# Deeper weight and leaky buffers, longer PE lag, and a smaller mask ring in the attention pipeline

A Trainium2 kernel in raw Bass, reviewed for correctness before it was run.

## The reference

~~~python
import numpy as np
import jax
import jax.numpy as jnp
def _softmax(x, axis=-1):
    return jax.nn.softmax(x, axis=axis)
def _gelu(x):
    return jax.nn.gelu(x, approximate=True)
def _silu(x):
    return jax.nn.silu(x)
def _sigmoid(x):
    return jax.nn.sigmoid(x)
def _layernorm(x, axis=-1, eps=1e-05):
    m = jnp.mean(x, axis=axis, keepdims=True)
    v = jnp.var(x, axis=axis, keepdims=True)
    return (x - m) / jnp.sqrt(v + eps)
def _scatter_add(tgt, idx, src, axis=0):
    return tgt.at[idx].add(src)
def _segment_sum(src, seg, n):
    return jax.ops.segment_sum(src, seg, n)
kernel_name = 'mk_adj_resnorm_d1_adj_r2_fb9445'
def setup_inputs(seed: int=0):
    np.random.seed(seed)
    _w = jnp.asarray
    def _rec_inputs():
        import jax
        import jax.numpy as jnp
        _gk = jax.random.key(seed)
        x = -9.806e-05 + 1 * jax.random.normal(jax.random.fold_in(_gk, 1), (4096, 64), jnp.float32)
        _w = (1.0 + jnp.arange(4096, dtype=jnp.float32)) ** (-0.5)
        _w = _w / _w.mean()
        _pij = jnp.clip(0.000488281 * _w[:, None] * _w[None, :], 0.0, 1.0)
        _a = jax.random.uniform(jax.random.fold_in(_gk, 2), (4096, 4096)) < _pij
        adj = _a.astype(jnp.int32)
        return (x, adj)
    x, adj = _rec_inputs()
    def _L0_gnn_setup():
        import jax, jax.numpy as jnp
        import numpy as np
        ALPHA = 0.2
        NEG_BIG = -9000000000000000.0
        key = jax.random.key(seed)
        k1, k2, k3, k4, k5 = jax.random.split(key, 5)
        N, M, F_in, F_out = (4096, 4096, 64, 64)
        item_embs = jax.random.normal(k1, (N, F_in), dtype=jnp.float32)
        entity_embs = jax.random.normal(k2, (M, F_in), dtype=jnp.float32)
        adj = jax.random.randint(k3, (N, M), 0, 2, dtype=jnp.int32)
        W = jax.random.normal(k4, (F_in, F_out), dtype=jnp.float32)
        a = jax.random.normal(k5, (2 * F_out, 1), dtype=jnp.float32)
        return {'item_embs': item_embs, 'entity_embs': entity_embs, 'adj': adj, 'W': W, 'a': a}
    _L0_gnn_all = _L0_gnn_setup()
    _L0_gnn_in = {k: v for k, v in _L0_gnn_all.items() if k in ('entity_embs', 'W', 'a')}
    del _L0_gnn_all
    return {'x': x, 'adj': adj, 'L0_gnn_entity_embs': _L0_gnn_in['entity_embs'], 'L0_gnn_W': _L0_gnn_in['W'], 'L0_gnn_a': _L0_gnn_in['a']}
def reference(x, adj, L0_gnn_entity_embs, L0_gnn_W, L0_gnn_a):
    import jax
    import jax.numpy as jnp
    def _L0_gnn_ref(item_embs, entity_embs, adj, W, a):
        import jax, jax.numpy as jnp
        import numpy as np
        ALPHA = 0.2
        NEG_BIG = -9000000000000000.0
        F_out = W.shape[1]
        Wh = item_embs @ W
        We = entity_embs @ W
        a1 = a[:F_out, 0]
        a2 = a[F_out:, 0]
        scores = (Wh @ a1)[:, None] + (We @ a2)[None, :]
        e = jnp.where(scores > 0, scores, ALPHA * scores)
        e = jnp.where(adj > 0, e, NEG_BIG)
        attention = jax.nn.softmax(e, axis=1)
        entity_emb_weighted = attention @ entity_embs
        h_prime = entity_emb_weighted + item_embs
        return jax.nn.elu(h_prime)
    x = _layernorm(x + _L0_gnn_ref(x, L0_gnn_entity_embs, adj, L0_gnn_W, L0_gnn_a), axis=-1)
    return x
_drawn_inputs = setup_inputs
def setup_inputs(seed=0):
    import zlib
    import numpy as np
    out = dict(_drawn_inputs(seed))
    spreads = {}
    factors = {}
    for name, (base, spread) in spreads.items():
        noise = np.random.default_rng([zlib.crc32(name.encode()), seed]).standard_normal(out[name].shape)
        drawn = base * np.exp(spread * noise) if base else spread * noise
        out[name] = jnp.asarray(drawn.astype(out[name].dtype))
    for name, factor in factors.items():
        out[name] = (out[name] * factor).astype(out[name].dtype)
    return out
~~~

## The kernel before

This version passed the check below.

~~~python
import numpy as np
import concourse.bass as bass
from concourse import mybir
from contextlib import ExitStack
P = 128
N, M, F = 4096, 4096, 64
SIZES = (4, 8, 8, 7, 5)
T = max(SIZES)
NG = len(SIZES)
TILE0 = [sum(SIZES[:g]) for g in range(NG)]
NT = N // P
NB = M // P
H = M // 2
HB = NB // 2
HALVES = [(g, f, t) for g in range(NG) for f in range(2) for t in range(SIZES[g])]
RING = 28
AHEAD = 4
SLOTS = 4
PARTS = 6
SUM_BLOCKS = 7
ACT_FIRST, ACT_LAST = 5, 3
LAG = 4
FA = F + 1
ALPHA = 0.2
BIG = 8192.0
EPS = 1e-5
def attention_layernorm(nc, x, adj, ent_blocks, turned_in, weights_in, out):
    fp32, bf16, i32 = mybir.dt.float32, mybir.dt.bfloat16, mybir.dt.int32
    ALU, ACT, AX = mybir.AluOpType, mybir.ActivationFunctionType, mybir.AxisListType
    def rows(a, g):
        part = a[P * TILE0[g]:P * (TILE0[g] + SIZES[g]), :]
        return part.rearrange("(p t) m -> p t m", p=P)
    ctx = ExitStack()
    with ctx:
        def sb(name, shape, dt):
            return ctx.enter_context(nc.sbuf_tensor(name, shape, dt))
        def sem(name):
            return ctx.enter_context(nc.semaphore(name))
        mask = sb("mask", [P, RING, H], bf16)
        qn = sb("qn", [P, M], bf16)
        found = sb("found", [P, H], bf16)
        pb = sb("pb", [P, N], fp32)
        ent_sb = sb("ent_sb", [P, NB, FA], fp32)
        x_sb = sb("x_sb", [P, T, F], fp32)
        leaky = sb("leaky", [P, SLOTS, P * T], fp32)
        wts = sb("wts", [P, SLOTS, P * T], fp32)
        diag = sb("diag", [P, 2, T, P], bf16)
        ident = sb("ident", [P, P], bf16)
        w_sb = sb("w_sb", [F, 2 * F + 2], fp32)
        a_rep = sb("a_rep", [F, 2, P], fp32)
        wa_rep = sb("wa_rep", [P, 2, P], fp32)
        wa2_row = sb("wa2_row", [P, F], fp32)
        onesf = sb("onesf", [P, P], fp32)
        identf = sb("identf", [P, P], fp32)
        acc_sb = sb("acc_sb", [FA, P * T], fp32)
        qcol = sb("qcol", [P, NB], fp32)
        q_hi = sb("q_hi", [P, NB], fp32)
        q_lo = sb("q_lo", [P, NB], fp32)
        pcol = sb("pcol", [P, NT], fp32)
        qm = sb("qm", [P, 2], fp32)
        qg = sb("qg", [P, 2], fp32)
        margin = sb("margin", [P, 1], fp32)
        qabs = sb("qabs", [P, 1], fp32)
        qrange = sb("qrange", [P, 1], fp32)
        qmin_neg = sb("qmin_neg", [P, 1], fp32)
        qmin = sb("qmin", [P, 1], fp32)
        qinv = sb("qinv", [P, 1], fp32)
        qoff = sb("qoff", [P, 1], fp32)
        top = sb("top", [P, 2, NT], fp32)
        empty = sb("empty", [P, NT], fp32)
        st = sb("st", [P, 4, T], fp32)
        ent_sum = sb("ent_sum", [P, FA], fp32)
        h = sb("h", [P, T, FA], fp32)
        e = sb("e", [P, T, F], fp32)
        y = sb("y", [P, T, F], fp32)
        total = sb("total", [P, T], fp32)
        minus1 = sb("minus1", [P, T], fp32)
        mean = sb("mean", [P, T], fp32)
        var = sb("var", [P, T], fp32)
        rstd = sb("rstd", [P, T], fp32)
        mhalf = sb("mhalf", [P, T], fp32)
        y_out = sb("y_out", [P, T, F], fp32)
        ent_wa2 = wts[:, 0:2, :].rearrange("p s (b f) -> p (s b) f", f=F)
        turned = mask[:, RING - 4:RING, :].rearrange("p t m -> p (t m)").bitcast(fp32)
        X = [ctx.enter_context(nc.psum_tensor(f"X{i}", [P, P * T], fp32)) for i in range(3)]
        acc = [ctx.enter_context(nc.psum_tensor(f"acc{i}", [P, 512], fp32)) for i in range(2)]
        bank = [X[i][:, 512 * k:512 * k + 512] for i in range(3) for k in range(2)] + [a[:, :] for a in acc]
        w_in = sem("w_in")
        cols_in = [sem(f"cols_in{k}") for k in range(2)]
        ent_in = sem("ent_in")
        adj_in = [sem(f"adj_in{i}") for i in range(AHEAD)]
        x_in = sem("x_in")
        out_done = sem("out_done")
        ident_done = sem("ident_done")
        const_done = sem("const_done")
        wa_zero = sem("wa_zero")
        wa_mm = sem("wa_mm")
        wa_done = sem("wa_done")
        rep_done = sem("rep_done")
        qcol_step = sem("qcol_step")
        qmax_done = sem("qmax_done")
        q_all = sem("q_all")
        q_step = sem("q_step")
        q_parts = sem("q_parts")
        scale_done = sem("scale_done")
        q_mm = sem("q_mm")
        p_mm = sem("p_mm")
        q_lo_rows = sem("q_lo_rows")
        q_hi_rows = sem("q_hi_rows")
        p_rows = sem("p_rows")
        pcol_mm = sem("pcol_mm")
        pcol_done = sem("pcol_done")
        sum_mm = sem("sum_mm")
        sum_done = sem("sum_done")
        top_done = sem("top_done")
        mask_done = sem("mask_done")
        act_mask_done = sem("act_mask_done")
        st_step = sem("st_step")
        diag_done = sem("diag_done")
        x_done = sem("x_done")
        leaky_done = sem("leaky_done")
        leaky_last_done = sem("leaky_last_done")
        z_done = sem("z_done")
        w_done = sem("w_done")
        w_used = sem("w_used")
        acc_free = sem("acc_free")
        sums_done = sem("sums_done")
        sums_free = sem("sums_free")
        ep_step = sem("ep_step")
        att_done = sem("att_done")
        elu_step = sem("elu_step")
        elu_done = sem("elu_done")
        y_done = sem("y_done")
        last_step = sem("last_step")
        last_att_done = sem("last_att_done")
        last_elu_done = sem("last_elu_done")
        last_var_done = sem("last_var_done")
        last_rstd_done = sem("last_rstd_done")
        last_done = sem("last_done")
        block = ctx.enter_context(nc.Block())
        SUMS = LAG + 3
        passes = []
        for g in range(NG):
            passes += [(g, b) for b in range(SUMS)] + [(g - 1, None)] * (g > 0) + [(g, b) for b in range(SUMS, NB)]
        passes.append((NG - 1, None))
        place = {at: n for n, at in enumerate(passes)}
        def slot(g, b):
            return X[place[g, b] % len(X)]
        def searched(g, b):
            return 0 if g + 1 == NG else -(-(b + 1) * 2 * SIZES[g + 1] // NB)
        qneg = top[:, 0, 0:NB]
        def sums_at(t):
            return slice(512 * (t // 4) + FA * (t % 4), 512 * (t // 4) + FA * (t % 4) + FA)
        def cols(g):
            return P * SIZES[g]
        def acc_parts(g):
            return [(a, min(512, cols(g) - 512 * a)) for a in range(-(-cols(g) // 512))]
        def by_act(n):
            g = HALVES[n][0]
            return n >= ACT_FIRST if g == 0 else n % 2 == 1 if g == 1 else n % 4 == 3 if g <= ACT_LAST else False
        def masks_of(act_ones, n):
            return sum(by_act(m) == act_ones for m in range(n + 1))
        def mask_made(engine, n):
            engine.wait_ge(act_mask_done if by_act(n) else mask_done, masks_of(by_act(n), n))
        def blocks_before(n):
            g, f, _ = HALVES[n]
            return NB * g + HB * (f + 1)
        def halves_before(g):
            return 2 * TILE0[g]
        @block.sync
        def _(sp):
            sp.dma_start(w_sb[:, :], weights_in).then_inc(w_in, 16)
            sp.dma_start(ent_sb[:, :, 0:F], ent_blocks).then_inc(ent_in, 16)
            for k in range(2):
                sp.dma_start(turned[:, H * k:H * k + H], turned_in[:, H * k:H * k + H]).then_inc(cols_in[k], 16)
            sp.dma_start(x_sb[:, 0:SIZES[0], :], rows(x, 0)).then_inc(x_in, 16)
            for g in range(NG):
                if g < NG - 1:
                    sp.wait_ge(y_done, g + 1)
                else:
                    sp.wait_ge(last_done, 1)
                sp.dma_start(rows(out, g), y_out[:, 0:SIZES[g], :]).then_inc(out_done, 16)
                if g + 1 < NG:
                    sp.dma_start(x_sb[:, 0:SIZES[g + 1], :], rows(x, g + 1)).then_inc(x_in, 16)
            sp.wait_ge(out_done, 16 * NG)
        @block.gpsimd
        def _(pool):
            pool.memset(ident[:, :], 0.0).then_inc(ident_done, 1)
            pool.memset(identf[:, :], 0.0).then_inc(ident_done, 1)
            pool.memset(minus1[:, :], -1.0).then_inc(ident_done, 1)
            pool.wait_ge(ident_done, 3)
            pool.affine_select(out=identf[:, :], in_=identf[:, :], compare_op=ALU.not_equal, fill=1.0,
                               base=0, pattern=[[-1, P]], channel_multiplier=1).then_inc(ident_done, 1)
            pool.affine_select(out=ident[:, :], in_=ident[:, :], compare_op=ALU.not_equal, fill=1.0,
                               base=0, pattern=[[-1, P]], channel_multiplier=1).then_inc(ident_done, 1)
            def load(n):
                g, f, t = HALVES[n]
                if n == RING - 4:
                    pool.wait_ge(pcol_mm, 2)
                if n >= RING and (n == RING or blocks_before(n - RING) != blocks_before(n - RING - 1)):
                    pool.wait_ge(x_done, blocks_before(n - RING))
                if n >= AHEAD:
                    mask_made(pool, n - AHEAD)
                pool.dma_start(mask[:, n % RING, :], rows(adj, g)[:, t, H * f:H * f + H]).then_inc(adj_in[n % AHEAD], 16)
            chained = [0]
            def chain(ins):
                chained[0] += 1
                ins.then_inc(ep_step, 1)
                pool.wait_ge(ep_step, chained[0])
            def add_up(total, src, n):
                width = F // 2
                while width:
                    to = e[:, 0:n, 0:width] if width > 1 else total[:, 0:n].unsqueeze(2)
                    chain(pool.tensor_tensor(to, src[:, 0:n, 0:width], src[:, 0:n, width:2 * width], ALU.add))
                    src, width = e, width // 2
            def finish(g, part):
                n = SIZES[g]
                y_g, e_g, x_gr = y[:, 0:n, :], e[:, 0:n, :], x_sb[:, 0:n, :]
                small = lambda a: a[:, 0:n]
                spread = lambda a: a[:, 0:n].unsqueeze(2).to_broadcast([P, n, F])
                if part == 0:
                    h_g, none = h[:, 0:n, 0:F], empty[:, TILE0[g]:TILE0[g] + n]
                    pool.wait_ge(diag_done, g + 1)
                    pool.wait_ge(sum_done, 1)
                    chain(pool.tensor_tensor(e_g, ent_sum[:, 0:F].unsqueeze(1).to_broadcast([P, n, F]),
                                             none.unsqueeze(2).to_broadcast([P, n, F]), ALU.mult))
                    chain(pool.tensor_scalar(small(total), none, float(M), 0.0, ALU.mult, ALU.add))
                    pool.wait_ge(sums_free, g + 1)
                    chain(pool.tensor_tensor(small(total).unsqueeze(2), small(total).unsqueeze(2), h[:, 0:n, F:FA], ALU.add))
                    chain(pool.tensor_tensor(h_g, h_g, e_g, ALU.add))
                    pool.wait_ge(x_in, 16 * (g + 1))
                    chain(pool.tensor_tensor(small(total), small(total), small(minus1), ALU.pow))
                    chain(pool.tensor_tensor(y_g, h_g, spread(total), ALU.mult))
                    pool.tensor_tensor(y_g, y_g, x_gr, ALU.add).then_inc(att_done, 1)
                elif part == 1:
                    pool.wait_ge(elu_done, g + 1)
                    chain(pool.tensor_tensor(y_g, y_g, e_g, ALU.add))
                    chain(pool.tensor_tensor(y_g, y_g, x_gr, ALU.add))
                elif part == 2:
                    add_up(mean, y, n)
                    chain(pool.tensor_scalar(small(mean), small(mean), 1.0 / F, 0.0, ALU.mult, ALU.add))
                elif part == 3:
                    chain(pool.tensor_tensor(y_g, y_g, spread(mean), ALU.subtract))
                    chain(pool.tensor_tensor(e_g, y_g, y_g, ALU.mult))
                elif part == 4:
                    add_up(var, e, n)
                    chain(pool.tensor_scalar(small(var), small(var), 1.0 / F, EPS, ALU.mult, ALU.add))
                    chain(pool.tensor_tensor(small(rstd), small(var), small(mhalf), ALU.pow))
                else:
                    if g >= 1:
                        pool.wait_ge(out_done, 16 * g)
                    pool.tensor_tensor(y_out[:, 0:n, :], y_g, spread(rstd), ALU.mult).then_inc(y_done, 1)
            pool.wait_ge(w_in, 16)
            pool.wait_ge(ent_in, 16)
            for n in range(AHEAD):
                load(n)
            pool.wait_ge(qmax_done, 2)
            pool.partition_all_reduce(qg[:, :], qm[:, :], P, bass.bass_isa.ReduceOp.max).then_inc(q_all, 1)
            parts = []
            for g in range(NG - 1):
                first = halves_before(g + 2) + searched(g + 1, SUMS) - 1 + AHEAD if g + 2 < NG else len(HALVES)
                parts += [(first + (part and part + 1), g, part) for part in range(PARTS)]
            for n in range(AHEAD, len(HALVES)):
                load(n)
                while parts[0][0] == n:
                    finish(*parts.pop(0)[1:])
            for _, g, part in parts:
                finish(g, part)
            n = SIZES[NG - 1]
            pool.wait_ge(last_var_done, 1)
            pool.tensor_tensor(rstd[:, 0:n], var[:, 0:n], mhalf[:, 0:n], ALU.pow).then_inc(last_rstd_done, 1)
        @block.scalar
        def _(act):
            act.wait_ge(const_done, 2)
            act.activation(rstd[:, :], mhalf[:, :], ACT.Exp)
            act.wait_ge(scale_done, 1)
            for c in range(4, 8):
                act.wait_ge(q_mm, c + 1)
                act.activation(qn[:, 512 * c:512 * c + 512], bank[c], ACT.Identity, bias=qoff[:, :],
                               scale=qinv[:, :]).then_inc(q_hi_rows, 1)
            for c in range(8):
                act.wait_ge(p_mm, c + 1)
                act.activation(pb[:, 512 * c:512 * c + 512], bank[c], ACT.Copy,
                               scale=1 - ALPHA).then_inc(p_rows, 1)
            act.wait_ge(p_rows, 8)
            act.wait_ge(q_parts, 1)
            def signs(n):
                part = mask[:, n % RING, :]
                act.wait_ge(adj_in[n % AHEAD], 16 * (n // AHEAD + 1))
                act.activation(part, part, ACT.Sign).then_inc(act_mask_done, 1)
            def weights(g, b):
                part = wts[:, b % SLOTS, 0:cols(g)]
                act.wait_ge(z_done, NB * g + b + 1)
                act.activation(part, part, ACT.Exp, bias=q_lo[:, b:b + 1]).then_inc(w_done, 1)
            def relus(g, b):
                act.activation(leaky[:, b % SLOTS, 0:cols(g)], pb[:, P * TILE0[g]:P * TILE0[g] + cols(g)], ACT.Relu,
                               bias=q_hi[:, b:b + 1]).then_inc(leaky_done, 1)
            def elu(g):
                y_g, e_g = y[:, 0:SIZES[g], :], e[:, 0:SIZES[g], :]
                act.wait_ge(att_done, g + 1)
                act.activation(e_g, y_g, ACT.Relu, scale=-1.0).then_inc(elu_step, 1)
                act.wait_ge(elu_step, 2 * g + 1)
                act.activation(e_g, e_g, ACT.Exp, scale=-1.0).then_inc(elu_step, 1)
                act.activation(y_g, y_g, ACT.Relu)
                act.wait_ge(elu_step, 2 * g + 2)
                act.activation(e_g, e_g, ACT.Copy, bias=-1.0).then_inc(elu_done, 1)
            def take_acc(g):
                act.wait_ge(w_used, NB * g + NB)
                if g:
                    act.wait_ge(sums_done, g)
                for a, n in acc_parts(g):
                    ins = act.activation(acc_sb[:, 512 * a:512 * a + n], acc[a][0:FA, 0:n], ACT.Copy)
                ins.then_inc(acc_free, 1)
            def take_sums(g):
                act.wait_ge(sums_done, g + 1)
                for k in range(0, SIZES[g], 4):
                    n = min(4, SIZES[g] - k)
                    ins = act.activation(h[:, k:k + n, :].rearrange("p t f -> p (t f)"),
                                         slot(g, None)[:, 128 * k:128 * k + FA * n], ACT.Copy)
                ins.then_inc(sums_free, 1)
            for n in range(halves_before(1)):
                if by_act(n):
                    signs(n)
            for g in range(NG):
                for b in range(NB):
                    if g and b == SLOTS:
                        take_acc(g - 1)
                    if g and b == 2 * SLOTS:
                        take_sums(g - 1)
                    if g and b == 4 * SLOTS:
                        elu(g - 1)
                    for n in range(searched(g, b - 1), searched(g, b)):
                        if by_act(halves_before(g + 1) + n):
                            signs(halves_before(g + 1) + n)
                    if b >= SLOTS:
                        weights(g, b - SLOTS)
                    elif g:
                        weights(g - 1, NB + b - SLOTS)
                    if g < NG - 1:
                        relus(g, b)
            for b in range(NB - SLOTS, NB):
                weights(NG - 1, b)
            take_acc(NG - 1)
            act.wait_ge(last_att_done, 1)
            e_last = e[:, 0:SIZES[NG - 1], :]
            act.activation(e_last, e_last, ACT.Exp).then_inc(last_elu_done, 1)
        @block.vector
        def _(dve):
            def clamp(n):
                part = mask[:, n % RING, :]
                dve.wait_ge(adj_in[n % AHEAD], 16 * (n // AHEAD + 1))
                dve.tensor_scalar(part, part, 1.0, 0.0, ALU.min, ALU.max).then_inc(mask_done, 1)
            dve.memset(onesf[:, :], 1.0).then_inc(const_done, 1)
            dve.memset(mhalf[:, :], -0.5).then_inc(const_done, 1)
            dve.memset(wa_rep[:, :, :], 0.0).then_inc(wa_zero, 1)
            dve.memset(ent_sb[:, :, F:FA], 1.0).then_inc(const_done, 1)
            dve.wait_ge(const_done, 1)
            dve.wait_ge(w_in, 16)
            dve.tensor_tensor(a_rep[:, :, :], onesf[0:F, :].unsqueeze(1).to_broadcast([F, 2, P]),
                              w_sb[:, 2 * F:2 * F + 2].unsqueeze(2).to_broadcast([F, 2, P]), ALU.mult).then_inc(rep_done, 1)
            dve.wait_ge(wa_mm, 1)
            dve.wait_ge(wa_zero, 1)
            dve.tensor_copy(wa_rep[0:F, 0, :], bank[0][0:F, P:2 * P]).then_inc(wa_done, 1)
            dve.tensor_copy(wa_rep[F:2 * F, 1, :], bank[0][F:2 * F, 0:P]).then_inc(wa_done, 1)
            dve.tensor_copy(wa2_row[:, :], bank[0][:, 2 * P:2 * P + F]).then_inc(wa_done, 1)
            dve.wait_ge(wa_done, 3)
            dve.wait_ge(ent_in, 16)
            dve.tensor_tensor(ent_wa2[:, :, :], ent_sb[:, :, 0:F], wa2_row[:, :].unsqueeze(1).to_broadcast([P, NB, F]),
                              ALU.mult).then_inc(qcol_step, 1)
            dve.wait_ge(qcol_step, 1)
            dve.tensor_reduce(qcol[:, :], ent_wa2[:, :, :], AX.X, ALU.add).then_inc(qcol_step, 1)
            dve.wait_ge(qcol_step, 2)
            dve.tensor_reduce(qm[:, 0:1], qcol[:, :], AX.X, ALU.max).then_inc(qmax_done, 1)
            dve.tensor_scalar(qneg, qcol[:, :], -1.0, None, ALU.mult).then_inc(q_step, 1)
            dve.wait_ge(q_step, 1)
            dve.tensor_reduce(qm[:, 1:2], qneg, AX.X, ALU.max).then_inc(qmax_done, 1)
            dve.tensor_scalar(q_hi[:, :], qcol[:, :], 1 - ALPHA, None, ALU.mult)
            dve.tensor_scalar(q_lo[:, :], qcol[:, :], ALPHA, None, ALU.mult).then_inc(q_parts, 1)
            dve.wait_ge(q_all, 1)
            dve.tensor_tensor(qabs[:, :], qg[:, 0:1], qg[:, 1:2], ALU.max)
            dve.tensor_tensor(qrange[:, :], qg[:, 0:1], qg[:, 1:2], ALU.add).then_inc(q_step, 1)
            dve.wait_ge(q_step, 2)
            dve.tensor_scalar(margin[:, :], qrange[:, :], 0.01, 1e-6, ALU.mult, ALU.add).then_inc(q_step, 1)
            dve.wait_ge(q_step, 3)
            dve.scalar_tensor_tensor(margin[:, :], qabs[:, :], 1e-4, margin[:, :], ALU.mult, ALU.add).then_inc(q_step, 1)
            dve.wait_ge(q_step, 4)
            dve.tensor_tensor(qmin_neg[:, :], qg[:, 1:2], margin[:, :], ALU.add)
            dve.scalar_tensor_tensor(qrange[:, :], margin[:, :], 2.0, qrange[:, :], ALU.mult, ALU.add).then_inc(q_step, 1)
            dve.wait_ge(q_step, 5)
            dve.reciprocal(qinv[:, :], qrange[:, :]).then_inc(q_step, 1)
            dve.tensor_scalar(qmin[:, :], qmin_neg[:, :], -1.0, None, ALU.mult)
            dve.wait_ge(q_step, 6)
            dve.tensor_tensor(qoff[:, :], qmin_neg[:, :], qinv[:, :], ALU.mult).then_inc(scale_done, 1)
            clamp(0)
            for i in range(2):
                dve.wait_ge(q_mm, 2 * i + 2)
                dve.tensor_scalar(qn[:, 1024 * i:1024 * i + 1024], X[i][:, :], qmin_neg[:, :], qinv[:, :], ALU.add,
                                  ALU.mult).then_inc(q_lo_rows, 1)
            dve.wait_ge(q_lo_rows, 2)
            def search(n):
                if n + 1 < len(HALVES) and not by_act(n + 1):
                    clamp(n + 1)
                g, f, t = HALVES[n]
                mask_made(dve, n)
                if n:
                    dve.wait_ge(top_done, n)
                dve.tensor_tensor_reduce(out=found[:, :], in0=mask[:, n % RING, :], in1=qn[:, H * f:H * f + H],
                                         scale=1.0, scalar=0.0, op0=ALU.mult, op1=ALU.max,
                                         accum_out=top[:, f, TILE0[g] + t:TILE0[g] + t + 1]).then_inc(top_done, 1)
            def make_diag(g):
                m = SIZES[g]
                s = slice(TILE0[g], TILE0[g] + m)
                n = 6 * g
                dve.wait_ge(top_done, halves_before(g) + 2 * m)
                dve.tensor_tensor(st[:, 3, 0:m], top[:, 0, s], top[:, 1, s], ALU.max).then_inc(st_step, 1)
                dve.wait_ge(st_step, n + 1)
                dve.tensor_scalar(empty[:, s], st[:, 3, 0:m], 0.0, None, ALU.is_le)
                dve.tensor_scalar(st[:, 0, 0:m], st[:, 3, 0:m], qrange[:, :], qmin[:, :], ALU.mult, ALU.add).then_inc(st_step, 1)
                dve.wait_ge(st_step, n + 2)
                dve.tensor_tensor(st[:, 1, 0:m], st[:, 0, 0:m], pcol[:, s], ALU.add).then_inc(st_step, 1)
                dve.wait_ge(st_step, n + 3)
                dve.tensor_scalar(st[:, 2, 0:m], st[:, 1, 0:m], 0.0, 1 - ALPHA, ALU.max, ALU.mult).then_inc(st_step, 1)
                dve.wait_ge(st_step, n + 4)
                dve.scalar_tensor_tensor(st[:, 2, 0:m], st[:, 0, 0:m], ALPHA, st[:, 2, 0:m], ALU.mult, ALU.add).then_inc(st_step, 1)
                dve.wait_ge(st_step, n + 5)
                dve.tensor_scalar(st[:, 3, 0:m], st[:, 2, 0:m], -1.0, BIG, ALU.mult, ALU.add).then_inc(st_step, 1)
                dve.wait_ge(st_step, n + 6)
                dve.tensor_tensor(diag[:, g % 2, 0:m], ident[:, :].unsqueeze(1).to_broadcast([P, m, P]),
                                  st[:, 3, 0:m].unsqueeze(2).to_broadcast([P, m, P]), ALU.mult).then_inc(diag_done, 1)
            def leaky_last(b):
                g = NG - 1
                dve.wait_ge(z_done, NB * g + b - SLOTS + 1)
                dve.tensor_scalar(leaky[:, b % SLOTS, 0:cols(g)], pb[:, P * TILE0[g]:P * TILE0[g] + cols(g)],
                                  q_hi[:, b:b + 1], 0.0, ALU.add, ALU.max).then_inc(leaky_last_done, 1)
            def exponents(g, b):
                i, n = NB * g + b, cols(g)
                if i >= SLOTS:
                    dve.wait_ge(w_used, i - SLOTS + 1)
                dve.wait_ge(x_done, i + 1)
                if g < NG - 1:
                    dve.wait_ge(leaky_done, i + 1)
                else:
                    dve.wait_ge(leaky_last_done, b + 1)
                dve.scalar_tensor_tensor(wts[:, i % SLOTS, 0:n], slot(g, b)[:, 0:n], -BIG, leaky[:, i % SLOTS, 0:n],
                                         ALU.add, ALU.add).then_inc(z_done, 1)
            def finish_last():
                g, n = NG - 1, SIZES[NG - 1]
                y_g, e_g, x_gr = y[:, 0:n, :], e[:, 0:n, :], x_sb[:, 0:n, :]
                spread = lambda a: a[:, 0:n].unsqueeze(2).to_broadcast([P, n, F])
                chained = [0]
                def chain(ins):
                    chained[0] += 1
                    ins.then_inc(last_step, 1)
                    dve.wait_ge(last_step, chained[0])
                dve.wait_ge(y_done, g)
                dve.wait_ge(sums_done, g + 1)
                for t in range(n):
                    row = TILE0[g] + t
                    ins = dve.scalar_tensor_tensor(h[:, t, :], ent_sum[:, :], empty[:, row:row + 1],
                                                   slot(g, None)[:, sums_at(t)], ALU.mult, ALU.add)
                chain(ins)
                chain(dve.reciprocal(total[:, 0:n], h[:, 0:n, F]))
                dve.wait_ge(x_in, 16 * (g + 1))
                chain(dve.tensor_tensor(y_g, h[:, 0:n, 0:F], spread(total), ALU.mult))
                chain(dve.tensor_tensor(y_g, y_g, x_gr, ALU.add))
                dve.tensor_scalar(e_g, y_g, 0.0, None, ALU.min).then_inc(last_att_done, 1)
                chain(dve.scalar_tensor_tensor(y_g, y_g, 0.0, x_gr, ALU.max, ALU.add))
                dve.wait_ge(last_elu_done, 1)
                chain(dve.scalar_tensor_tensor(y_g, e_g, -1.0, y_g, ALU.add, ALU.add))
                chain(dve.tensor_reduce(mean[:, 0:n], y_g, AX.X, ALU.add))
                chain(dve.scalar_tensor_tensor(y_g, spread(mean), -1.0 / F, y_g, ALU.mult, ALU.add))
                chain(dve.tensor_tensor(e_g, y_g, y_g, ALU.mult))
                chain(dve.tensor_reduce(var[:, 0:n], e_g, AX.X, ALU.add))
                dve.tensor_scalar(var[:, 0:n], var[:, 0:n], 1.0 / F, EPS, ALU.mult, ALU.add).then_inc(last_var_done, 1)
                dve.wait_ge(last_rstd_done, 1)
                dve.wait_ge(out_done, 16 * g)
                dve.tensor_tensor(y_out[:, 0:n, :], y_g, spread(rstd), ALU.mult).then_inc(last_done, 1)
            def supertile(g):
                if g == NG - 1:
                    leaky_last(0)
                for b in range(NB):
                    for n in range(searched(g, b - 1), searched(g, b)):
                        search(halves_before(g + 1) + n)
                        if n == 2 * SIZES[g + 1] - 1:
                            make_diag(g + 1)
                    if g == NG - 1 and b + 1 < NB:
                        leaky_last(b + 1)
                    exponents(g, b)
            for n in range(2 * SIZES[0]):
                if n == SIZES[0]:
                    dve.wait_ge(q_hi_rows, 4)
                search(n)
            dve.wait_ge(pcol_mm, 1)
            dve.tensor_copy(pcol[:, 0:SIZES[0]], acc[0][:, 512 - NT:512 - NT + SIZES[0]]).then_inc(pcol_done, 1)
            dve.wait_ge(pcol_done, 1)
            make_diag(0)
            dve.wait_ge(pcol_mm, 2)
            dve.tensor_copy(pcol[:, SIZES[0]:NT], acc[1][:, 512 - NT + SIZES[0]:512]).then_inc(pcol_done, 1)
            dve.wait_ge(sum_mm, 1)
            dve.tensor_reduce(ent_sum[:, :], acc[1][:, 0:FA * SUM_BLOCKS].rearrange("p (b f) -> p f b", f=FA),
                              AX.X, ALU.add).then_inc(sum_done, 1)
            for g in range(NG):
                supertile(g)
            finish_last()
        @block.tensor
        def _(pe):
            pe.wait_ge(w_in, 16)
            pe.wait_ge(rep_done, 1)
            pe.matmul(bank[0][:, 0:2 * P], w_sb[:, 0:2 * F], a_rep[:, :, :].rearrange("f k m -> f (k m)"), start=True, stop=True)
            pe.matmul(bank[0][:, 2 * P:2 * P + F], a_rep[:, 1, :], w_sb[:, 0:F], start=True, stop=True).then_inc(wa_mm, 1)
            pe.wait_ge(wa_done, 3)
            for c in range(8):
                if c % 4 == 0:
                    pe.wait_ge(cols_in[c // 4], 16)
                pe.matmul(bank[c], wa_rep[:, 0, :], turned[:, 512 * c:512 * c + 512], start=True, stop=True).then_inc(q_mm, 1)
            for c in range(8):
                if c < 4:
                    pe.wait_ge(q_lo_rows, c // 2 + 1)
                else:
                    pe.wait_ge(q_hi_rows, c - 3)
                pe.matmul(bank[c], wa_rep[:, 1, :], turned[:, 512 * c:512 * c + 512], start=True, stop=True).then_inc(p_mm, 1)
            def p_cols(a, first, last):
                for t in range(first, last):
                    ins = pe.matmul(acc[a][:, 512 - NT + t:512 - NT + t + 1], turned[:, P * t:P * t + P], wa_rep[:, 1, 0:1], start=True, stop=True)
                ins.then_inc(pcol_mm, 1)
            pe.wait_ge(p_rows, 7)
            p_cols(0, 0, SIZES[0])
            pe.wait_ge(p_rows, 8)
            pe.wait_ge(ent_in, 16)
            pe.wait_ge(const_done, 3)
            for b in range(0, NB, SUM_BLOCKS):
                k = min(SUM_BLOCKS, NB - b)
                ins = pe.matmul(acc[1][:, 0:FA * k], onesf[:, :], ent_sb[:, b:b + k, :].rearrange("p b f -> p (b f)"),
                                start=(b == 0), stop=(b + k >= NB))
            ins.then_inc(sum_mm, 1)
            p_cols(1, SIZES[0], NT)
            pe.wait_ge(pcol_done, 1)
            pe.wait_ge(ident_done, 5)
            def slot_free(g, b):
                n = place[g, b] - len(X)
                if n >= 0:
                    before, block = passes[n]
                    if block is None:
                        pe.wait_ge(sums_free, before + 1)
                    else:
                        pe.wait_ge(z_done, NB * before + block + 1)
            def turn(g, b):
                first = halves_before(g) + SIZES[g] * (b // HB)
                slot_free(g, b)
                for t in range(SIZES[g]):
                    ins = pe.matmul(slot(g, b)[:, P * t:P * t + P],
                                    mask[:, (first + t) % RING, P * (b % HB):P * (b % HB) + P],
                                    diag[:, g % 2, t, :], start=True, stop=True)
                ins.then_inc(x_done, 1)
            def weigh(g, b):
                i = NB * g + b
                pe.wait_ge(w_done, i + 1)
                if g and b == 0:
                    pe.wait_ge(acc_free, g)
                for a, n in acc_parts(g):
                    ins = pe.matmul(acc[a][0:FA, 0:n], ent_sb[:, b, :], wts[:, i % SLOTS, 512 * a:512 * a + n],
                                    start=(b == 0), stop=(b == NB - 1))
                ins.then_inc(w_used, 1)
            def turn_back(g):
                pe.wait_ge(acc_free, g + 1)
                slot_free(g, None)
                for t in range(SIZES[g]):
                    ins = pe.transpose(slot(g, None)[:, sums_at(t)],
                                       acc_sb[:, P * t:P * t + P], identf[0:FA, 0:FA])
                ins.then_inc(sums_done, 1)
            for g in range(NG):
                pe.wait_ge(diag_done, g + 1)
                for b in range(NB):
                    turn(g, b)
                    if g and b == SUMS - 1:
                        turn_back(g - 1)
                    if b >= LAG:
                        weigh(g, b - LAG)
                    elif g:
                        weigh(g - 1, NB + b - LAG)
            for b in range(NB - LAG, NB):
                weigh(NG - 1, b)
            turn_back(NG - 1)
def kernel(x, adj, L0_gnn_entity_embs, L0_gnn_W, L0_gnn_a):
    import concourse.bacc as bacc
    from concourse.bass_utils import run_bass_kernel_spmd
    x, adj, ent = np.asarray(x), np.asarray(adj), np.asarray(L0_gnn_entity_embs)
    w, a = np.asarray(L0_gnn_W), np.asarray(L0_gnn_a)
    parts = [x[P * a:P * (a + n)].reshape(P, n, F).transpose(2, 1, 0).reshape(F, P * n) for a, n in zip(TILE0, SIZES)]
    xT = np.concatenate(parts, axis=1)
    ent_blocks = ent.reshape(NB, P, F).transpose(1, 0, 2)
    turned_in = np.concatenate([ent.T, xT], axis=0)
    weights_in = np.concatenate([w.T, w.T, a.reshape(2, F).T], axis=1)
    arrays = {"x": x, "adj": adj, "ent_blocks": ent_blocks, "turned_in": turned_in, "weights_in": weights_in}
    arrays = {k: np.ascontiguousarray(v) for k, v in arrays.items()}
    nc = bacc.Bacc("TRN2", target_bir_lowering=False, num_devices=1)
    args = {k: nc.dram_tensor(f"{k}_dram", v.shape, mybir.dt.from_np(v.dtype), kind="ExternalInput").ap()
            for k, v in arrays.items()}
    out = nc.dram_tensor("out_dram", (N, F), mybir.dt.float32, kind="ExternalOutput").ap()
    attention_layernorm(nc, **args, out=out)
    r = run_bass_kernel_spmd(nc, [{f"{k}_dram": v for k, v in arrays.items()}], core_ids=[0])
    return r.results[0]["out_dram"]
~~~

## The change

The change deepens the software pipeline between VectorE, ScalarE and TensorE from four blocks to five. `wts` and `leaky` get five slots, `LAG` and the new `AHEAD_LEAKY` become 5, and every slot index is taken from the global block number because 32 blocks do not divide by five. The extra SBUF is paid for by cutting the mask ring from 28 to 26 halves. The ScalarE epilogue steps stay at blocks 8 and 16, now written as plain numbers.

~~~diff
--- before.py
+++ after.py
@@ -12,15 +12,16 @@
 NB = M // P
 H = M // 2
 HB = NB // 2
 HALVES = [(g, f, t) for g in range(NG) for f in range(2) for t in range(SIZES[g])]
-RING = 28
+RING = 26
 AHEAD = 4
-SLOTS = 4
+SLOTS = 5
 PARTS = 6
 SUM_BLOCKS = 7
 ACT_FIRST, ACT_LAST = 5, 3
-LAG = 4
+AHEAD_LEAKY = 5
+LAG = 5
 FA = F + 1
 ALPHA = 0.2
 BIG = 8192.0
 EPS = 1e-5
@@ -288,13 +289,13 @@
                 part = mask[:, n % RING, :]
                 act.wait_ge(adj_in[n % AHEAD], 16 * (n // AHEAD + 1))
                 act.activation(part, part, ACT.Sign).then_inc(act_mask_done, 1)
             def weights(g, b):
-                part = wts[:, b % SLOTS, 0:cols(g)]
+                part = wts[:, (NB * g + b) % SLOTS, 0:cols(g)]
                 act.wait_ge(z_done, NB * g + b + 1)
                 act.activation(part, part, ACT.Exp, bias=q_lo[:, b:b + 1]).then_inc(w_done, 1)
             def relus(g, b):
-                act.activation(leaky[:, b % SLOTS, 0:cols(g)], pb[:, P * TILE0[g]:P * TILE0[g] + cols(g)], ACT.Relu,
+                act.activation(leaky[:, (NB * g + b) % SLOTS, 0:cols(g)], pb[:, P * TILE0[g]:P * TILE0[g] + cols(g)], ACT.Relu,
                                bias=q_hi[:, b:b + 1]).then_inc(leaky_done, 1)
             def elu(g):
                 y_g, e_g = y[:, 0:SIZES[g], :], e[:, 0:SIZES[g], :]
                 act.wait_ge(att_done, g + 1)
@@ -322,24 +323,24 @@
                 if by_act(n):
                     signs(n)
             for g in range(NG):
                 for b in range(NB):
-                    if g and b == SLOTS:
+                    if g and b == AHEAD_LEAKY:
                         take_acc(g - 1)
-                    if g and b == 2 * SLOTS:
+                    if g and b == 8:
                         take_sums(g - 1)
-                    if g and b == 4 * SLOTS:
+                    if g and b == 16:
                         elu(g - 1)
                     for n in range(searched(g, b - 1), searched(g, b)):
                         if by_act(halves_before(g + 1) + n):
                             signs(halves_before(g + 1) + n)
-                    if b >= SLOTS:
-                        weights(g, b - SLOTS)
+                    if b >= AHEAD_LEAKY:
+                        weights(g, b - AHEAD_LEAKY)
                     elif g:
-                        weights(g - 1, NB + b - SLOTS)
+                        weights(g - 1, NB + b - AHEAD_LEAKY)
                     if g < NG - 1:
                         relus(g, b)
-            for b in range(NB - SLOTS, NB):
+            for b in range(NB - AHEAD_LEAKY, NB):
                 weights(NG - 1, b)
             take_acc(NG - 1)
             act.wait_ge(last_att_done, 1)
             e_last = e[:, 0:SIZES[NG - 1], :]
@@ -429,9 +430,9 @@
                                   st[:, 3, 0:m].unsqueeze(2).to_broadcast([P, m, P]), ALU.mult).then_inc(diag_done, 1)
             def leaky_last(b):
                 g = NG - 1
                 dve.wait_ge(z_done, NB * g + b - SLOTS + 1)
-                dve.tensor_scalar(leaky[:, b % SLOTS, 0:cols(g)], pb[:, P * TILE0[g]:P * TILE0[g] + cols(g)],
+                dve.tensor_scalar(leaky[:, (NB * g + b) % SLOTS, 0:cols(g)], pb[:, P * TILE0[g]:P * TILE0[g] + cols(g)],
                                   q_hi[:, b:b + 1], 0.0, ALU.add, ALU.max).then_inc(leaky_last_done, 1)
             def exponents(g, b):
                 i, n = NB * g + b, cols(g)
                 if i >= SLOTS:
~~~

## The check

The check is the build for the chip, then a run in the instruction-level simulator with its race detector on. The run must end, and the outputs must be finite and agree with the reference within bounds. The ways it can end:

A. it passes
B. a data race: two accesses to the same memory (SBUF, PSUM or DRAM) that nothing orders, a PSUM bank conflict among them
C. a semaphore race: a wait that different increments can meet, or an increment or clear that is not ordered with a wait and can change what the wait sees
D. deadlock or hang: instructions wait on each other for ever, whether the build finds the cycle, the simulator stops, or the run times out
E. NaN or inf turns up in an output or on the way
F. wrong values: finite, but they differ from the reference by more than the check allows
G. a read of memory that was never written or still holds another tile's data, or an access out of bounds
H. the build refuses the kernel: no space, an operand or instruction that the hardware rules do not allow, or a check of the builder such as low-precision accumulation
I. the chip stops the program with an error

## The review, before the run

**Slot indices.** `NB` = 32 is not a multiple of 5, so one leftover `b % SLOTS` would mix up buffers from g = 1 on. `weights`, `relus` and `leaky_last` now use `(NB * g + b) % SLOTS`. `exponents` and `weigh` already used `i % SLOTS`. The call `weights(g - 1, NB + b - AHEAD_LEAKY)` gives global index i-5, as intended. All five agree.

**`wts` reuse.** `exponents(i)` waits `w_used >= i - SLOTS + 1`, so `weigh(i-5)` has read the slot. ScalarE's in-place Exp waits `z_done`, and PE waits `w_done`. The `ent_wa2` alias on slots 0 and 1 is finished early on VectorE itself.

**`leaky` reuse.** `relus` has no wait of its own. In the same trip, `weights` of index i-5 first waits `z_done >= i-4`, so the last reader of that slot is done. This needs `AHEAD_LEAKY == SLOTS`, and both are 5. At the handover, `leaky_last(0)` writes slot 128 % 5 = 3, last read by index 123, and waits `z_done >= 124`. In the last supertile, `leaky_last(b+1)` waits for 125+b while VectorE has already issued 128+b exponents.

**PE/ACT/DVE cycle.** At step b, PE does `turn(b)` and then `weigh(b-5)`. ScalarE does `weights(b-5)` and then `relus(b)`. `exponents(b)` needs `weigh(b-5)`, which needs `exponents(b-5)`. There is no cycle.

**Epilogue positions.**
- `take_acc(g-1)` at b = 5 waits `w_used >= 32g`. `weigh(g-1, 31)` runs at PE step 4, and `weigh(g, 0)` at step 5 waits `acc_free`.
- `SUMS` = 8, so `turn_back` follows `turn(g,7)`, which matches `passes`. Its slot needs `exponents(g,5)`, which needs `weigh(g,0)` and `relus(g,5)`, both available at step 5.
- `take_sums` at b = 8 comes after PE step 7. The slot is next wanted by `turn(g,10)`, which waits `sums_free`.

**Mask ring of 26.** This place deserves the least trust, because loads, searches and turns can block one another.
- `turned` is now ring slots 22 to 25. `load(22)` waits `pcol_mm >= 2`, after every matmul that reads `turned`.
- During g = 1, halves 34 to 39 replace halves 8 to 13 and need `x_done >= 48`, that is `turn(1,15)`. Half 34 is first wanted by the clamp in `search(33)` at b = 18.
- During g = 2, half 42 needs 64, which is the end of supertile 1, and is first clamped at b = 2. Half 50 needs 80 and is first clamped at b = 20.
- During g = 3, half 58 needs 96, reached before that supertile starts.
- Clamps that look into the next supertile, 40 (needs 48, at b = 30) and 54 (needs 80, at b = 29), are satisfied.
- The skip of repeated waits is sound because Pool issues loads in order.

**Pool epilogue against loads.** The first parts land at loads 32, 47 and 60.
- `finish(0,0)` after load 32 waits for ScalarE step (1,8), which needs signs only through half 27.
- `load(34)` comes before `finish(0,1)` and waits for `turn(1,15)`. That turn needs `exponents(1,12)`, hence halves up to 30 and clamps already loaded.
- `elu(0)` at step 16 needs `att_done` from part 0 and signs through half 31.
- For g = 2, loads reach 49 before part 1, while signs through 46 suffice. For g = 3, ScalarE signs nothing.
- No loop closes.

**SBUF.** The mask loses 2 × 4096 B per partition, and `leaky` and `wts` gain 4096 B each. The total is unchanged from a version that built.

**PSUM.** Three two-bank X slots and two `acc` banks, as before. From the fourth pass on, each reuse of an X slot waits on the reader `slot_free` names, and between supertiles the `acc` banks wait on `acc_free`.

**Semaphores.** Each touched counter has one incrementing engine, and `adj_in` still has one load in flight per semaphore.

**Uninitialised reads.** The new slot 4 is written over `0:cols(g)` before it is read over the same width.

**Numerics.** Operations and accumulation order are unchanged.

Chances: A 92%, B 2%, C 0.5%, D 3%, E 0.3%, F 1%, G 0.5%, H 0.6%, I 0.1%.

Forecast: A

## The result

The version passed the check.

## An earlier try

An earlier version of this change failed with a data race:

~~~text
RaceCondition: Single-core race (core 0)
WRITE(leaky) without proper synchronization with prior op WRITE(leaky) which is Activation instruction #81, but this WRITE is only synchronized with Activation instructions through #74.
Prior Instruction I-587 : ACT Activation out=[dt.float32@leaky_set:[[5120, 128], [1, 512]]] in=[dt.float32@pb_set:[[4096, 128], [1, 512]], dt.float32@q_hi_set+30:[[32, 128], [1, 1]], 1, 0] func=ActivationFunctionType.Relu  update:S[leaky_done]++1
Current Instruction I-593 : ACT Activation out=[dt.float32@leaky_set:[[5120, 128], [1, 1024]]] in=[dt.float32@pb_set+512:[[4096, 128], [1, 1024]], dt.float32@q_hi_set:[[32, 128], [1, 1]], 1, 0] func=ActivationFunctionType.Relu  update:S[leaky_done]++1
~~~

From that version to this one:

~~~diff
--- before.py
+++ after.py
@@ -290,11 +290,11 @@
                 act.wait_ge(adj_in[n % AHEAD], 16 * (n // AHEAD + 1))
                 act.activation(part, part, ACT.Sign).then_inc(act_mask_done, 1)
             def weights(g, b):
-                part = wts[:, b % SLOTS, 0:cols(g)]
+                part = wts[:, (NB * g + b) % SLOTS, 0:cols(g)]
                 act.wait_ge(z_done, NB * g + b + 1)
                 act.activation(part, part, ACT.Exp, bias=q_lo[:, b:b + 1]).then_inc(w_done, 1)
             def relus(g, b):
-                act.activation(leaky[:, b % SLOTS, 0:cols(g)], pb[:, P * TILE0[g]:P * TILE0[g] + cols(g)], ACT.Relu,
+                act.activation(leaky[:, (NB * g + b) % SLOTS, 0:cols(g)], pb[:, P * TILE0[g]:P * TILE0[g] + cols(g)], ACT.Relu,
                                bias=q_hi[:, b:b + 1]).then_inc(leaky_done, 1)
             def elu(g):
                 y_g, e_g = y[:, 0:SIZES[g], :], e[:, 0:SIZES[g], :]
@@ -431,7 +431,7 @@
             def leaky_last(b):
                 g = NG - 1
                 dve.wait_ge(z_done, NB * g + b - SLOTS + 1)
-                dve.tensor_scalar(leaky[:, b % SLOTS, 0:cols(g)], pb[:, P * TILE0[g]:P * TILE0[g] + cols(g)],
+                dve.tensor_scalar(leaky[:, (NB * g + b) % SLOTS, 0:cols(g)], pb[:, P * TILE0[g]:P * TILE0[g] + cols(g)],
                                   q_hi[:, b:b + 1], 0.0, ALU.add, ALU.max).then_inc(leaky_last_done, 1)
             def exponents(g, b):
                 i, n = NB * g + b, cols(g)
~~~

## Which parts matter

Each of these was run through the same check:

- the change without its part at lines 16 to 18 (from `RING = 28`) of the kernel before: failed with a data race ("RaceCondition: Single-core race (core 0) / WRITE(leaky) without proper synchronization with prior op WRITE(leaky) which is Activation instruction #17, but this WRITE is only synchronized with Activation instructions through #14. / Prior Instruction I-489 : ACT Activation out=[dt.float32@leaky_set:[[4096, 128], [1, 512]]] in=[dt.float32@pb_set:[[4096, 128], [1, 512]], dt.float32@q_hi_set:[[32, 128], [1, 1]], 1, 0] func=ActivationFunctionType.Relu  update:S[leaky_done]++1")
- the change without its part at lines 292 to 292 (from `part = wts[:, b % SLOTS, 0:cols(g)]`) of the kernel before: produced NaN or inf ("NonfiniteError: dt.float32@wts_set:[[5120, 128], [1, 1024]]_acted has 5 nonfinite elements, 0.003814697265625%")

## Why

The change holds because three groups of lines moved together: the slot count, the distances that protect a slot, and the index that picks it.

**Distance against slots.** `relus` writes `leaky` with no wait of its own. Its protection is the preceding `weights` call in the same ScalarE trip, five blocks back, which runs `act.wait_ge(z_done, NB * g + b + 1)` for its own block. For global block i, that means `exponents` through i-5 are done before slot i % 5 is rewritten. The first five trips of g = 0 have no `weights` call, and they touch five fresh slots.

The run without lines 16 to 18 has `SLOTS = 4` with `AHEAD_LEAKY = 5`, and it fails on exactly this. The prior write printed is the Relu of g = 0, block 0 (512 columns, `q_hi_set` without offset). By the code, block 4 is the next user of slot 0, and ScalarE reaches it before any `weights` call.

**Index against trip.** 32 blocks divide by 4 but not by 5, so `b % SLOTS` and `i % SLOTS` part ways from g = 1. The earlier try kept `b % SLOTS` in `weights`, `relus` and `leaky_last`. Its message pairs the Relu with `q_hi_set+30` (g = 0, block 30, slot 0) with the Relu at `pb_set+512`, block 0 of g = 1, also sent to slot 0. These are global blocks 30 and 32, two apart, while the wait covers only blocks up to 27.

With `(NB * g + b) % SLOTS` the second goes to slot 2, last used by block 27, which is covered.

**The same index in `weights`.** Restoring only line 292 gave 5 nonfinite elements in a 1024-column `wts` operand. Only supertiles 1 and 2 are that wide. There, Exp runs on another slot than the one `exponents` filled for that block.

A plausible reading starts from slot 0's upper 512 columns. Supertile 0 fills only 512 columns, so those still hold `ent_wa2` products, and Exp of a large one overflows. The message does not name the elements, so this stays an inference.

**`wts` reuse.** `dve.wait_ge(w_used, i - SLOTS + 1)` orders `exponents(i)` after `weigh(i-5)`. PE issues that in the same step after `turn(i)`, which `exponents(i)` needs anyway, so `LAG = 5` closes no loop.

**The accumulator hand-over.** ScalarE calls `weights(g-1, 31)` in trip b = 4 and `take_acc(g - 1)` in trip b = 5. `take_acc` waits `w_used` for that block.

Had `take_acc` stayed at b = 4, ScalarE would stop there while `weigh(g-1, 31)` on PE waits for a `w_done` increment that stands later in ScalarE's code. That would be a deadlock (not run).

**Transposed sums.** `SUMS = LAG + 3` moves `turn_back` to PE step 7. Its X slot was last used by `turn(g, 5)`. `exponents(g, 5)` needs `weigh(g, 0)` and `relus(g, 5)` (in the last supertile `leaky_last(5)` on VectorE), both reachable once `take_acc` has run. `take_sums` at trip 8 then finds its producer ahead of it.

**Mask ring of 26.** `turned` now lies in slots 22 to 25, and `load` guards it with `if n == RING - 4:`. Reuse is guarded by `blocks_before(n - RING)`. Both follow `RING` by formula.

**What the runs do not settle.** `RING = 26` was never varied alone; the run that restored 28 also restored `SLOTS = 4`. Summing the declared tensors gives roughly 208,500 bytes per partition, and 28 halves with five slots would add about 8 KiB. By the Trainium skill's SBUF page (about 208 KiB usable) that would probably not fit (not run). The hunks for `take_acc`, `take_sums` and `elu`, and the index in `leaky_last`, have no run of their own.

## On a chip

The pass shows ordering and values but says nothing of whether the deeper pipeline is faster on a chip. One open point is that GpSimd still does epilogue arithmetic beside VectorE instructions with two SBUF inputs, and the Trainium skill's SBUF page says the two contend for a shared read interface; what that costs here rests on nothing shown.

## The review in hindsight

The deciding step was the first one: "so one leftover `b % SLOTS` would mix up buffers from g = 1 on", followed by checking all five users. The earlier try failed on that index, and the line 292 run failed with it restored in `weights` alone.

The second decisive step was finding that `relus` has no wait of its own and borrows the one in `weights`. The run with `SLOTS = 4` failed there.

One statement is too strong: "This needs `AHEAD_LEAKY == SLOTS`". By the arithmetic of the wait, `AHEAD_LEAKY` no larger than `SLOTS` is enough for that hazard; only a larger value loses the cover.

The review gave the mask ring the least trust. The passing run agrees with its counts. Every fault shown lay in the slot index or the slot distance, and no run put a fault in the ring alone.

## What to carry to other kernels

When a ring's slot count changes, test whether the inner trip count is still a multiple of it. If not, check that every user indexes by the same global counter: three users left on the local index gave a race in one run, and one user left on it gave nonfinite values in another.
For a writer without its own wait, find the neighbouring wait that covers it and compare that wait's distance with the slot count. A distance of five over four slots was a race at the first reuse.
